# A change to a kernel

A Trainium2 kernel in Tile for eight cores. Each change is traced through the code before it is run; then its result is given, and at the end why.

## The inputs

From the reference program:

~~~python
kernel_name = 'mk_early_fusion_d1_tok_img1024_r4_e53ca8'
~~~

The reference program's inputs, by name, type and shape, before any split over the cores:

~~~text
x: bfloat16 [16, 3, 96, 96]
txt: bfloat16 [16, 32, 256]
L0_tok_cls_token: bfloat16 [1, 1, 256]
L0_tok_cls_pos_embedding: bfloat16 [1, 1, 256]
L0_tok_ln1_g: bfloat16 [768]
L0_tok_ln1_b: bfloat16 [768]
L0_tok_W: bfloat16 [768, 256]
L0_tok_bias: bfloat16 [256]
L0_tok_ln2_g: bfloat16 [256]
L0_tok_ln2_b: bfloat16 [256]
L0_attn_wq: bfloat16 [256, 256]
L0_attn_wk: bfloat16 [256, 256]
L0_attn_wv: bfloat16 [256, 256]
L0_attn_wo: bfloat16 [256, 256]
L0_ffn_gate_w: bfloat16 [8, 256]
L0_ffn_beta: bfloat16 [8]
L0_ffn_gate_proj_w: bfloat16 [8, 256, 512]
L0_ffn_up_proj_w: bfloat16 [8, 256, 512]
L0_ffn_down_proj_w: bfloat16 [8, 512, 256]
L0_ffn_shared_gate_w: bfloat16 [1, 256, 512]
L0_ffn_shared_up_w: bfloat16 [1, 256, 512]
L0_ffn_shared_down_w: bfloat16 [1, 512, 256]
~~~

## The kernel

This version passes the check below.

~~~python
import numpy as np
import concourse.bass as bass
import concourse.tile as tile
from concourse import mybir
from concourse.kernels.custom_comms.operand import DstId, remote_transfer
from concourse.libnrt import PhysicalAddress, get_dma_mask_from_physical, logical_to_physical_core_id
ACT = mybir.ActivationFunctionType
ALU = mybir.AluOpType
AX = mybir.AxisListType
BF = mybir.dt.bfloat16
F32 = mybir.dt.float32
FH = mybir.dt.float16
T = 69
NP = 36
EPS = 1e-5
def input_shard_spec():
    eight = ("core_a", "core_b", "hbm")
    return {"x": (eight, None, None, None), "txt": (eight, None, None)}
def _tables():
    bf = mybir.dt.np(BF)
    def pack(items, rows):
        cols, parts, pos = {}, [], 0
        for name, arr in items:
            full = np.zeros((rows, arr.shape[1]), np.float32)
            full[: arr.shape[0]] = arr
            cols[name] = (pos, arr.shape[1])
            parts.append(full)
            pos += arr.shape[1]
        return np.concatenate(parts, 1), cols
    eye = np.eye(128, dtype=np.float32)
    rot = np.zeros((128, 128), np.float32)
    for i in range(0, 128, 2):
        rot[i + 1, i] = -1.0
        rot[i, i + 1] = 1.0
    m8 = np.zeros((128, 8), np.float32)
    for h in range(8):
        m8[16 * h : 16 * h + 16, h] = 1
    rep = np.zeros((16, 2, 3, 112), np.float32)
    for s_ in range(2):
        for c in range(3):
            for p in range(16):
                rep[p, s_, c, 64 * s_ + 16 * c + p] = 1
    ca, cola = pack([("M8", m8), ("IR", np.concatenate([eye, rot], 1))], 128)
    selh = np.zeros((2, 77, T), np.float32)
    for b in range(2):
        selh[b, 68, 0:NP] = 1
        selh[b, 64, NP] = selh[b, 65, NP] = 1
        for i in range(32):
            selh[b, 32 * b + i, 37 + i] = 1
    selg = np.zeros((77, 100), np.float32)
    selg[67] = 1
    selb = np.zeros((77, 100), np.float32)
    selb[66] = 1
    selt = np.zeros((77, 8), np.float32)
    for i in range(8):
        selt[69 + i, i] = 1
    seqpos = np.concatenate([np.arange(1, 37), [0], np.arange(37, 69)])
    mq = np.where(seqpos[None, :] > seqpos[:, None], -1e30, 0.0).astype(np.float32)
    mk = np.ascontiguousarray(mq.T)
    omega = 1.0 / 10000.0 ** (np.arange(64, dtype=np.float64) / 63)
    y, x = np.meshgrid(np.arange(6), np.arange(6), indexing="ij")
    y = y.reshape(-1)[:, None] * omega[None]
    x = x.reshape(-1)[:, None] * omega[None]
    pe = np.concatenate([np.sin(x), np.cos(x), np.sin(y), np.cos(y)], 1).astype(np.float32)
    peh = pe.astype(bf).astype(np.float32)
    cb, colb = pack(
        [("SELH0", selh[0]), ("SELH1", selh[1]), ("SELG", selg), ("SELB", selb), ("SELT", selt), ("MQ", mq), ("MK", mk),
         ("PEH", peh), ("PEL", pe - peh)], 77)
    freqs = 1.0 / 10000.0 ** (np.arange(0, 16, 2, dtype=np.float64) / 16)
    ang = seqpos[:, None] * freqs[None, :]
    cos = np.repeat(np.cos(ang), 2, axis=1).T
    sin = np.repeat(np.sin(ang), 2, axis=1).T
    cs = np.stack([np.tile(cos, (8, 1)), np.tile(sin, (8, 1))], 1)
    cs = np.concatenate([cs.reshape(128, -1), eye[:, :T]], 1)
    return rep.reshape(16, -1).astype(bf), ca.astype(bf), cola, cb.astype(bf), colb, cs.astype(np.float32)
def _to_rank0(arm, buf, src, sem):
    rank = arm.logical % 8
    node = arm.node_id_4 & 1
    first = (arm.logical - rank) % 128
    here = logical_to_physical_core_id(first + rank, node, trn_type="TRN2")
    there = logical_to_physical_core_id(first, node, trn_type="TRN2")
    pa = PhysicalAddress.from_phys(there)
    return remote_transfer(
        dst_ids=[DstId(rid=pa.rid, pnc=pa.pnc)],
        dma_engine_mask=get_dma_mask_from_physical(here, there),
        remote_sem=sem,
        src=src,
        dst=buf[:, rank],
    )
def _arrivals(arm):
    node = arm.node_id_4 & 1
    phys = [logical_to_physical_core_id(i, node, trn_type="TRN2") for i in range(8)]
    return sum(get_dma_mask_from_physical(p, phys[0]).bit_count() for p in phys[1:])
def kernel(tc, ins, outs):
    nc = tc.nc
    rep, ca, cola, cb_, colb, cs = _tables()
    rdram = nc.inline_tensor(rep, name="ktab_r")
    adram = nc.inline_tensor(ca, name="ktab_a")
    bdram = nc.inline_tensor(cb_, name="ktab_b")
    fdram = nc.inline_tensor(cs, name="ktab_f")
    mm = nc.tensor.matmul
    V_, A_, G_ = nc.vector, nc.scalar, nc.gpsimd
    def bc(ap, shape):
        return ap.broadcast_to(shape)
    with tc.sbuf_pool(name="sb", bufs=1) as sb:
        def S(shape, name, dt=BF):
            return sb.tile(shape, dt, name=name)
        X = S([112, 128, 16], "X")
        Xb = X[:].rearrange("p (b t) j -> p b t j", b=2)
        Wt = S([112, 8, 256], "Wt")
        gb1 = S([16, 2, 48], "gb1")
        R = S([16, 2, 3, 112], "R")
        A = S([128, ca.shape[1]], "A")
        B = S([77, cb_.shape[1]], "B")
        CSt = S([128, 3, T], "CSt", F32)
        tt = S([77, 256], "tt")
        betab = S([T, 8], "betab")
        dum = S([128, 512], "dum")
        ones = S([128, 1], "ones")
        V_.memset(dum[:], 0.0)
        V_.memset(X[32:64, 0:100], 0.0)
        V_.memset(ones[:], 1.0)
        V_.memset(Wt[32:64], 0.0)
        V_.memset(X[:, 36:64], 0.0)
        def load_x(eng, b, c):
            eng.dma_start(
                out=X[16 * c : 16 * c + 16, 64 * b : 64 * b + 36, :].rearrange("p (g w) j -> p g (w j)", w=6),
                in_=ins["x"][b, c].rearrange("(h p) w -> p h w", p=16),
            )
        Wsrc = ins["L0_tok_W"][:, :].rearrange("(p s q c) d -> s c p q d", p=16, s=2, q=8, c=3)
        def load_w(eng, s, c):
            eng.dma_start(out=Wt[64 * s + 16 * c : 64 * s + 16 * c + 16], in_=Wsrc[s, c])
        load_x(nc.gpsimd, 0, 2)
        load_x(nc.gpsimd, 1, 2)
        nc.gpsimd.dma_start(out=gb1[:, 0], in_=ins["L0_tok_ln1_g"][:].rearrange("(p f) -> p f", p=16))
        nc.gpsimd.dma_start(out=gb1[:, 1], in_=ins["L0_tok_ln1_b"][:].rearrange("(p f) -> p f", p=16))
        nc.gpsimd.dma_start(out=R[:].rearrange("p s c d -> p (s c d)"), in_=rdram[:, :])
        load_w(nc.sync, 0, 0)
        load_w(nc.scalar, 0, 1)
        load_x(nc.sync, 0, 0)
        load_x(nc.scalar, 0, 1)
        load_x(nc.sync, 1, 0)
        load_x(nc.scalar, 1, 1)
        load_w(nc.sync, 1, 0)
        load_w(nc.scalar, 1, 1)
        load_w(nc.sync, 0, 2)
        load_w(nc.scalar, 1, 2)
        nc.scalar.preload_act_table_set("natural_log_exp_and_others")
        nc.gpsimd.dma_start(out=A[:], in_=adram[:, :])
        nc.gpsimd.dma_start(out=tt[66:67], in_=ins["L0_tok_bias"][:].unsqueeze(0))
        nc.gpsimd.dma_start(out=tt[67:68], in_=ins["L0_tok_ln2_g"][:].unsqueeze(0))
        nc.gpsimd.dma_start(out=tt[68:69], in_=ins["L0_tok_ln2_b"][:].unsqueeze(0))
        nc.gpsimd.dma_start(out=tt[65:66], in_=ins["L0_tok_cls_pos_embedding"][0])
        nc.gpsimd.dma_start(out=tt[64:65], in_=ins["L0_tok_cls_token"][0])
        nc.sync.dma_start(out=B[:], in_=bdram[:, :])
        nc.sync.dma_start(out=tt[0:64], in_=ins["txt"][:, :, :].rearrange("b t d -> (b t) d"))
        wraw = {}
        for n in "kqvo":
            wraw[n] = S([128, 2, 256], "wraw_" + n)
            nc.sync.dma_start(out=wraw[n][:], in_=ins["L0_attn_w" + n][:, :].rearrange("(o p) i -> p o i", p=128))
        nc.gpsimd.dma_start(out=tt[69:77], in_=ins["L0_ffn_gate_w"][:, :])
        nc.gpsimd.dma_start(out=CSt[:].rearrange("p a t -> p (a t)"), in_=fdram[:, :])
        nc.gpsimd.dma_start(out=betab[:], in_=ins["L0_ffn_beta"][:].partition_broadcast(T))
        wg, wu, wd = [], [], []
        for e in range(9):
            if e == 0:
                gsrc, usrc, dsrc = (ins["L0_ffn_shared_%s_w" % n][0] for n in ("gate", "up", "down"))
            else:
                gsrc, usrc, dsrc = (ins["L0_ffn_%s_proj_w" % n][e - 1] for n in ("gate", "up", "down"))
            g = S([128, 2, 512], "wg%d" % e)
            u = S([128, 2, 512], "wu%d" % e)
            d = S([128, 4, 256], "wd%d" % e)
            nc.sync.dma_start(out=g[:], in_=gsrc.rearrange("(k p) m -> p k m", p=128))
            nc.sync.dma_start(out=u[:], in_=usrc.rearrange("(k p) m -> p k m", p=128))
            nc.sync.dma_start(out=d[:], in_=dsrc.rearrange("(m p) h -> p m h", p=128))
            wg.append(g)
            wu.append(u)
            wd.append(d)
        def ka(name, rows=128):
            p, n = cola[name]
            return A[0:rows, p : p + n]
        def kb(name, rows=77):
            p, n = colb[name]
            return B[0:rows, p : p + n]
        I128 = ka("IR")[:, 0:128]
        IR = ka("IR")
        I69 = ka("IR", T)[:, 0:T]
        I69F = CSt[0:T, 2]
        epsc = S([128, 1], "epsc", F32)
        V_.memset(epsc[:], EPS)
        mhalf = S([T, 1], "mhalf", F32)
        V_.memset(mhalf[:], -0.5)
        onef = S([1, 1], "onef", F32)
        V_.memset(onef[:], 1.0)
        V = [S([T, 16, 17], "V%d" % b, FH) for b in range(2)]
        every = [S([T, 8, 256], "every%d" % b) for b in range(2)]
        GX = S([112, 128, 8], "GX")
        GL = S([112, 128, 8], "GL")
        X2 = S([112, 128, 8], "X2")
        M8 = S([128, 8, T], "M8", FH)
        def gap(t):
            return t[:].rearrange("p (b t) j -> p b t j", b=2)[:, :, 36:64]
        def act(t):
            return t[:].rearrange("p (b t) j -> p b t j", b=2)[:, :, 0:36]
        for t in (GX, GL, X2):
            V_.memset(gap(t), 0.0)
        for b in range(2):
            G_.memset(V[b][:], 1.0)
            G_.memset(every[b][:], 0.0)
        with tc.psum_pool(name="pa", bufs=1) as ps:
            def P1(shape, name):
                return ps.tile(shape, F32, name=name, tag="one", bufs=7)
            man = tc.manual_schedule(engines={mybir.EngineType.PE, mybir.EngineType.DVE, mybir.EngineType.Activation})
            man.__enter__()
            def rstd_of(out, var, eps, power=-0.5):
                A_.activation(out, var, ACT.Ln, bias=eps)
                A_.activation(out, out, ACT.Exp, scale=power)
            def dummy(n):
                for i in range(n):
                    mm(dps[:, 0:256], lhsT=dum[:, 0:128], rhs=dum[:, 0:256], start=True, stop=True)
            dps = ps.tile([128, 512], F32, name="dps", tag="acc", bufs=1)
            dummy(16)
            gbp = P1([112, 2, 8], "gbp")
            gbv = gb1[:].rearrange("p i (s q c) -> p i s q c", s=2, c=3)
            for s_ in range(2):
                for c in range(3):
                    mm(gbp[:], lhsT=R[:, s_, c], rhs=gbv[:, :, s_, :, c], start=(s_ + c == 0), stop=(s_ + c == 3))
            gbb = S([112, 2, 8], "gbb")
            gbf = S([112, 8], "gbf", F32)
            V_.tensor_copy(gbb[:], gbp[:])
            V_.tensor_copy(gbf[:], gbp[:, 0])
            for b in range(2):
                V_.tensor_copy(Xb[64:112, b, 0:36, 0:8], Xb[0:48, b, 0:36, 8:16])
            V_.tensor_tensor(act(GX), Xb[:, :, 0:36, 0:8], bc(gbb[:, 0:1].unsqueeze(1), [112, 2, 36, 8]), op=ALU.mult)
            for k in range(8):
                V_.scalar_tensor_tensor(
                    act(GL)[:, :, :, k], Xb[:, :, 0:36, k], gbf[:, k : k + 1], act(GX)[:, :, :, k], op0=ALU.mult, op1=ALU.subtract
                )
            A_.activation(act(X2), Xb[:, :, 0:36, 0:8], ACT.Square)
            zt = P1([100, 256], "zt")
            z = zt[:]
            gct = P1([100, 2, 256], "gct")
            gc = gct[:]
            hpt = P1([T, 2, 256], "hpt")
            hp = hpt[:]
            g2 = P1([100, 256], "g2")
            dummy(3)
            for k in range(8):
                mm(gc[:, 0], lhsT=bc(gbb[:, 0, k : k + 1], [112, 100]), rhs=Wt[:, k], start=(k == 0), stop=(k == 7))
            sr = P1([1, 2, 128], "sr")
            for i, src in ((0, X), (1, X2)):
                for k in range(8):
                    mm(sr[:, i, 0:100], lhsT=ones[0:112], rhs=src[:, 0:100, k], start=(k == 0), stop=(k == 7))
            srow = S([1, 2, 128], "srow", F32)
            A_.activation(srow[:, :, 0:100], sr[:, :, 0:100], ACT.Copy)
            for k in range(8):
                mm(gc[:, 1], lhsT=bc(gbb[:, 1, k : k + 1], [112, 100]), rhs=Wt[:, k], start=(k == 0), stop=False)
            st1 = P1([100, 2], "st1")
            for i in range(2):
                mm(st1[:, i : i + 1], lhsT=srow[:, i, 0:100], rhs=onef[:], start=True, stop=True)
            mm(gc[:, 1], lhsT=kb("SELB"), rhs=tt[0:77], start=False, stop=True)
            for k in range(8):
                mm(z, lhsT=GX[:, 0:100, k], rhs=Wt[:, k], start=(k == 0), stop=False)
            for k in range(8):
                mm(z, lhsT=GL[:, 0:100, k], rhs=Wt[:, k], start=False, stop=(k == 7))
            mm(g2[:], lhsT=kb("SELG"), rhs=tt[:], start=True, stop=True)
            for b in range(2):
                mm(hp[:, b], lhsT=kb("SELH%d" % b), rhs=tt[:], start=True, stop=False, skip_group_check=True)
                mm(hp[0:36, b], lhsT=I69[0:36, 0:36], rhs=kb("PEH", 36), start=False, stop=False, skip_group_check=True)
                mm(hp[0:36, b], lhsT=I69[0:36, 0:36], rhs=kb("PEL", 36), start=False, stop=True, skip_group_check=True)
            negmu = S([100, 1], "negmu", F32)
            musq = S([100, 1], "musq", F32)
            var1 = S([100, 1], "var1", F32)
            std1 = S([100, 1], "std1", F32)
            epst = S([100, 1], "epst", F32)
            V_.tensor_scalar(negmu[:], st1[:, 0:1], -1.0 / 768, None, op0=ALU.mult)
            V_.tensor_tensor(musq[:], negmu[:], negmu[:], op=ALU.mult)
            V_.scalar_tensor_tensor(var1[:], st1[:, 1:2], 1.0 / 768, musq[:], op0=ALU.mult, op1=ALU.subtract)
            rstd_of(std1[:], var1[:], epsc[0:100], 0.5)
            V_.tensor_scalar(epst[:], var1[:], EPS, EPS, op0=ALU.add, op1=ALU.mult)
            tc_ = S([100, 256], "tc_", F32)
            t2 = S([100, 256], "t2", F32)
            A_.activation(tc_[:], gc[:, 1], ACT.Copy, scale=std1[:])
            V_.scalar_tensor_tensor(tc_[:], gc[:, 0], negmu[:], tc_[:], op0=ALU.mult, op1=ALU.add)
            V_.tensor_tensor(t2[:], tc_[:], z, op=ALU.add)
            wqk = S([128, 2, 2, 2, 2, 128], "wqk")
            wv = S([128, 2, 256], "wv")
            wo = S([128, 2, 256], "wo")
            gT = S([128, 2, 8], "gT")
            def prep_qk(i, ic, copy):
                p = P1([128, 2, 2, 128], "wp")
                for o in range(2):
                    mm(p[:, o], lhsT=wraw["qk"[i]][:, o, 128 * ic : 128 * ic + 128], rhs=IR, start=True, stop=True)
                copy(wqk[:, ic, i], p[:].rearrange("p o r d -> p r o d"))
            def prep_vo(n, dst, copy):
                p = P1([128, 2, 256], "wp")
                for ic in range(2):
                    for o in range(2):
                        mm(
                            p[:, ic, 128 * o : 128 * o + 128],
                            lhsT=wraw[n][:, o, 128 * ic : 128 * ic + 128],
                            rhs=I128,
                            start=True,
                            stop=True,
                        )
                copy(dst[:], p[:])
            def acopy(out, in_):
                A_.activation(out, in_, ACT.Copy)
            h = [S([T, 256], "h%d" % b, F32) for b in range(2)]
            bst = S([100, 6], "bst", F32)
            mv2 = S([100, 2], "mv2", F32)
            rs2 = S([100, 1], "rs2", F32)
            t3 = S([100, 256], "t3", F32)
            for b in range(2):
                A_.activation(h[b][:], hp[:, b], ACT.Copy)
            V_.bn_stats(bst[:], t2[:])
            V_.bn_aggr(mv2[:], bst[:])
            rstd_of(rs2[:], mv2[:, 1:2], epst[:])
            V_.scalar_tensor_tensor(t3[:], t2[:], mv2[:, 0:1], g2[:], op0=ALU.subtract, op1=ALU.mult)
            prep_qk(1, 0, acopy)
            prep_qk(1, 1, acopy)
            G_.tensor_copy(M8[:], bc(ka("M8").unsqueeze(2), [128, 8, T]))
            def LN2(b):
                lo = 64 * b
                V_.scalar_tensor_tensor(
                    h[b][0:36], t3[lo : lo + 36], rs2[lo : lo + 36], hp[0:36, b], op0=ALU.mult, op1=ALU.add
                )
            norms, live = {}, {}
            def LNS(src, name, b, pool=False):
                st = S([T, 6], "%sst_%d" % (name, b), F32)
                mv = S([T, 2], "%smv_%d" % (name, b), F32)
                rs = S([T, 1], "%srs_%d" % (name, b), F32)
                norms[name, b] = mv, rs
                V_.bn_stats(st[:], src[:])
                V_.bn_aggr(mv[:], st[:])
                if pool:
                    V_.tensor_scalar(mv[:, 1:2], mv[:, 1:2], EPS, None, op0=ALU.add)
                    G_.tensor_tensor(rs[:], mv[:, 1:2], mhalf[:], op=ALU.pow)
                else:
                    rstd_of(rs[:], mv[:, 1:2], epsc[0:T])
            def LNA(dst, src, name, b):
                mv, rs = norms[name, b]
                V_.tensor_scalar(dst[:], src[:], mv[:, 0:1], rs[:], op0=ALU.subtract, op1=ALU.mult)
            def FLIP(key, src, n):
                p = live[key] = P1([128, n, T], "flip")
                for k in range(n):
                    mm(p[:, k], lhsT=src[:, 128 * k : 128 * k + 128], rhs=I69F, start=True, stop=True)
            def SPLIT(dst, key, copy=None):
                p = live[key]
                (copy or acopy)(dst[:, 0], p[:])
                V_.tensor_tensor(dst[:, 1], p[:], dst[:, 0], op=ALU.subtract)
            two = range(2)
            xnw = [S([128, 2, 2, T], "xn%d" % b, FH) for b in two]
            xn = [t[:, 0] for t in xnw]
            cbr = [S([128, 8, 70], "cbr%d" % b, FH) for b in two]
            xc = [S([128, 8, 2, 70], "xc%d" % b, FH) for b in two]
            h1 = [S([T, 256], "h1_%d" % b, F32) for b in two]
            xa = [S([T, 256], "xa_%d" % b, F32) for b in two]
            xf = [S([T, 256], "xf_%d" % b, F32) for b in two]
            xaT = [S([128, 2, 2, T], "xaT%d" % b, FH) for b in two]
            rc = [S([128, 2, 4, T], "rc_%d" % b, F32) for b in two]
            qkT = [S([128, 2, 2, T], "qkT%d" % b, FH) for b in two]
            kx = [S([128, 2, 8, T], "kx%d" % b, FH) for b in two]
            negmax = [S([T, 4, 4], "negmax_%d" % b) for b in two]
            PT = [S([T, 4, 4, T], "PT_%d" % b, FH) for b in two]
            On = [S([T, 2, 128], "On_%d" % b, F32) for b in two]
            OT = [S([128, 2, 2, T], "OT_%d" % b, FH) for b in two]
            rec = [S([T, 2, 8], "rec_%d" % b, F32) for b in two]
            def QK(b):
                for r in range(2):
                    qk = live["qk", b, r] = P1([128, 4, T], "qk")
                    for i in (1, 0):
                        for o in range(2):
                            for k in range(2):
                                mm(
                                    qk[:, i * 2 + o],
                                    lhsT=wqk[:, k, i, r, o, :],
                                    rhs=xaT[b][:, 0, k],
                                    start=(k == 0),
                                    stop=(k == 1),
                                )
            def VV(b):
                vp = P1([T, 256], "vp")
                for w in range(2):
                    for k in range(2):
                        mm(vp[:], lhsT=xaT[b][:, w, k], rhs=wv[:, k, :], start=(k + w == 0), stop=(k + w == 2))
                A_.activation(V[b][:, :, 0:16], vp[:].rearrange("t (h d) -> t h d", h=16), ACT.Copy)
            def RC(b, r):
                V_.tensor_tensor(rc[b][:, r], live["qk", b, r][:], bc(CSt[:, r : r + 1], [128, 4, T]), op=ALU.mult)
            def RA(b):
                V_.tensor_tensor(qkT[b][:].rearrange("p i o t -> p (i o) t"), rc[b][:, 0], rc[b][:, 1], op=ALU.add)
            def KX(b, o):
                V_.tensor_tensor(kx[b][:, o], bc(qkT[b][:, 1, o : o + 1], [128, 8, T]), M8[:], op=ALU.mult)
            def SC(b, u):
                sc = live["sc", b, u] = P1([T, 4, T], "sc")
                o, j = u // 2, u % 2
                mm(sc[:], lhsT=I69, rhs=bc(kb("MQ", T).unsqueeze(1), [T, 4, T]), start=True, stop=False)
                mm(sc[:], lhsT=qkT[b][:, 0, o, :], rhs=kx[b][:, o, 4 * j : 4 * j + 4, :], start=False, stop=True)
            def MX(b, u):
                V_.tensor_reduce(negmax[b][:, u], live["sc", b, u][:], axis=AX.X, op=ALU.max, negate=True)
            def ST(b, u):
                sT = live["sT", b, u] = P1([T, 4, T], "sT")
                o, j = u // 2, u % 2
                mm(sT[:], lhsT=I69, rhs=bc(kb("MK", T).unsqueeze(1), [T, 4, T]), start=True, stop=False, skip_group_check=True)
                for hd in range(4):
                    mm(sT[:, hd], lhsT=kx[b][:, o, 4 * j + hd, :], rhs=qkT[b][:, 0, o, :], start=False, stop=False, skip_group_check=True)
                for hd in range(4):
                    mm(sT[:, hd], lhsT=bc(negmax[b][:, u, hd : hd + 1], [T, T]), rhs=I69, start=False, stop=(hd == 3), skip_group_check=True)
            def EX(b, u):
                A_.activation(PT[b][:, u], live["sT", b, u][:], ACT.Exp, scale=0.25)
            def AV(b, u):
                if u % 2 == 0:
                    live["av", b, u // 2] = P1([T, 8, 17], "av")
                av = live["av", b, u // 2]
                for hd in range(4):
                    mm(av[:, 4 * (u % 2) + hd, :], lhsT=PT[b][:, u, hd, :], rhs=V[b][:, 4 * u + hd, :], start=True, stop=True)
            def NM(b, o):
                av = live["av", b, o]
                V_.reciprocal(rec[b][:, o], av[:, :, 16])
                V_.tensor_tensor(
                    On[b][:, o].rearrange("t (h d) -> t h d", h=8),
                    av[:, :, 0:16],
                    bc(rec[b][:, o].unsqueeze(2), [T, 8, 16]),
                    op=ALU.mult,
                )
            def FO(b, o):
                FLIP(("ot", b, o), On[b][:, o], 1)
            def FS(b, o):
                SPLIT(OT[b][:, :, o : o + 1], ("ot", b, o))
            def WO(b):
                wp = live["wo", b] = P1([T, 256], "wop")
                for k in range(2):
                    for w in range(2):
                        mm(wp[:], lhsT=OT[b][:, w, k], rhs=wo[:, k], start=(k + w == 0), stop=(k + w == 2))
            def RES(b):
                V_.tensor_tensor(h1[b][:], live["wo", b][:], h[b][:], op=ALU.add)
            bl = [S([T, 8], "bl_%d" % b, F32) for b in two]
            top = [S([T, 8], "top_%d" % b, F32) for b in two]
            sg = [S([T, 8], "sg_%d" % b, F32) for b in two]
            ce = [S([T, 8], "ce_%d" % b) for b in two]
            def GATE(b):
                lg = live["lg", b] = P1([T, 8], "lg")
                for i in range(2):
                    for k in range(2):
                        mm(lg[:], lhsT=xnw[b][:, i, k], rhs=gT[:, k, :], start=(k + i == 0), stop=(k + i == 2))
            def PICK(b):
                lg = live["lg", b]
                V_.tensor_tensor(bl[b][:], lg[:], betab[:], op=ALU.add)
                if b == 0:
                    A_.activation(sg[b][:], lg[:], ACT.Exp, scale=-1.0)
                else:
                    A_.activation(sg[b][:], lg[:], ACT.Tanh, scale=0.5)
                V_.max(top[b][:], bl[b][:])
                if b == 0:
                    V_.tensor_scalar(sg[b][:], sg[b][:], 1.0, None, op0=ALU.add)
                    V_.reciprocal(sg[b][:], sg[b][:])
                else:
                    V_.tensor_scalar(sg[b][:], sg[b][:], 0.5, 0.5, op0=ALU.mult, op1=ALU.add)
                V_.scalar_tensor_tensor(ce[b][:], bl[b][:], top[b][:, 1:2], sg[b][:], op0=ALU.is_ge, op1=ALU.mult)
            def SPREAD(b):
                for g in range(2):
                    cbp = P1([128, 4, T], "cbp")
                    for e in range(4):
                        mm(cbp[:, e], lhsT=bc(ce[b][:, 4 * g + e : 4 * g + e + 1], [T, 128]), rhs=I69, start=True, stop=True)
                    acopy(cbr[b][:, 4 * g : 4 * g + 4, 0:T], cbp[:])
            def XC(b):
                for g in range(2):
                    V_.tensor_tensor(
                        xc[b][:, 4 * g : 4 * g + 4, :, 0:T],
                        bc(xn[b][:, :, 0:T].unsqueeze(1), [128, 4, 2, T]),
                        bc(cbr[b][:, 4 * g : 4 * g + 4, 0:T].unsqueeze(2), [128, 4, 2, T]),
                        op=ALU.mult,
                    )
            def UP(e, b):
                G, U = P1([128, 4 * T], "G"), P1([128, 4 * T], "U")
                G, U = G[:], U[:]
                for w, dst in ((wg[e], G), (wu[e], U)):
                    for m in range(4):
                        for k in range(2):
                            rhs = xn[b][:, k, 0:T] if e == 0 or w is wg[e] else xc[b][:, e - 1, k, 0:T]
                            mm(dst[:, m * T : m * T + T], lhsT=w[:, k, 128 * m : 128 * m + 128], rhs=rhs, start=(k == 0), stop=(k == 1))
                sl = sb.tile([128, 4 * T], BF, name="sl", tag="sl", bufs=4)
                hh = live["hh", e, b] = sb.tile([128, 4, T], BF, name="hh", tag="hh", bufs=4)
                A_.activation(sl[:], G, ACT.Silu)
                V_.tensor_tensor(hh[:].rearrange("p m t -> p (m t)"), sl[:], U, op=ALU.mult)
            def DOWN(e, b):
                hh = live["hh", e, b]
                for m in range(2):
                    for k in range(4):
                        mm(
                            acc[:, b, m], lhsT=wd[e][:, k, 128 * m : 128 * m + 128], rhs=hh[:, k],
                            start=(e == 0 and b == 0 and k == 0 and m == 0), stop=(e == 8 and k == 3 and m == 1),
                            skip_group_check=True,
                        )
            dummy(8)
            LN2(0)
            LNS(h[0], "a", 0)
            LN2(1)
            prep_qk(0, 0, acopy)
            LNA(xa[0], h[0], "a", 0)
            dummy(6)
            FLIP("xa0", xa[0], 2)
            LNS(h[1], "a", 1)
            SPLIT(xaT[0], "xa0")
            prep_qk(0, 1, acopy)
            LNA(xa[1], h[1], "a", 1)
            QK(0)
            FLIP("xa1", xa[1], 2)
            SPLIT(xaT[1], "xa1")
            RC(0, 0)
            RC(0, 1)
            prep_vo("v", wv, acopy)
            RA(0)
            QK(1)
            KX(0, 0)
            VV(0)
            RC(1, 0)
            SC(0, 0)
            MX(0, 0)
            SC(0, 1)
            KX(0, 1)
            VV(1)
            MX(0, 1)
            RC(1, 1)
            prep_vo("o", wo, acopy)
            ttp = P1([128, 2, 8], "ttp")
            for k in range(2):
                mm(ttp[:, k, :], lhsT=tt[:, 128 * k : 128 * k + 128], rhs=kb("SELT"), start=True, stop=True)
            A_.activation(gT[:], ttp[:], ACT.Copy)
            seq = [(b, u) for b in two for u in range(4)]
            NS = len(seq)
            def pe_step(t):
                if t + 2 < NS:
                    SC(*seq[t + 2])
                if t < NS:
                    ST(*seq[t])
                if 0 <= t - 2 < NS:
                    AV(*seq[t - 2])
            def dve_mx(t):
                if t + 2 < NS:
                    MX(*seq[t + 2])
            def act_ex(t):
                if t < NS:
                    EX(*seq[t])
            pe_step(0); act_ex(0); dve_mx(0); RA(1); KX(1, 0)
            pe_step(1); act_ex(1); dve_mx(1)
            pe_step(2); act_ex(2); dve_mx(2); KX(1, 1)
            pe_step(3); act_ex(3); dve_mx(3); NM(0, 0)
            pe_step(4); FO(0, 0); act_ex(4); FS(0, 0); dve_mx(4)
            pe_step(5); act_ex(5); dve_mx(5); NM(0, 1)
            pe_step(6); FO(0, 1); act_ex(6); FS(0, 1)
            pe_step(7); WO(0); act_ex(7); NM(1, 0); RES(0); LNS(h1[0], "f", 0)
            pe_step(8); FO(1, 0); FS(1, 0);
            pe_step(9); NM(1, 1); LNA(xf[0], h1[0], "f", 0)
            dummy(4)
            FO(1, 1); FS(1, 1)
            FLIP("xf0", xf[0], 2)
            SPLIT(xnw[0], "xf0")
            WO(1)
            RES(1)
            GATE(0)
            LNS(h1[1], "f", 1, pool=True)
            PICK(0)
            nc.scalar.preload_act_table_set("silu_and_others")
            co_ = tc.collective(replica_groups=[list(range(8))], shared_outs=[e[:] for e in every], sems=2)
            co = co_.__enter__()
            acc = ps.tile([128, 2, 2, T], F32, name="acc", tag="acc", bufs=1)
            UP(0, 0)
            SPREAD(0)
            XC(0)
            UP(1, 0)
            DOWN(0, 0)
            LNA(xf[1], h1[1], "f", 1)
            FLIP("xf1", xf[1], 2)
            UP(2, 0)
            SPLIT(xnw[1], "xf1")
            DOWN(1, 0)
            GATE(1)
            UP(3, 0)
            PICK(1)
            DOWN(2, 0)
            SPREAD(1)
            UP(0, 1)
            XC(1)
            DOWN(3, 0)
            order = [(4, 0), (1, 1), (5, 0), (2, 1), (6, 0), (3, 1), (7, 0), (4, 1), (8, 0), (5, 1), (6, 1), (7, 1), (8, 1)]
            prev = (0, 1)
            for unit in order:
                UP(*unit)
                DOWN(*prev)
                prev = unit
            DOWN(*prev)
            out = outs[0][:, :, :].rearrange("(r b) t d -> b t r d", b=2)
            man.__exit__(None, None, None)
            for b in range(2):
                h2 = S([128, 2, T], "h2_%d" % b, FH)
                A_.activation(h2[:], acc[:, b], ACT.Copy)
                fo = P1([T, 256], "fo")
                for m in range(2):
                    mm(fo[:, 128 * m : 128 * m + 128], lhsT=h2[:, m], rhs=I128, start=True, stop=True)
                V_.tensor_tensor(every[b][:, 0], fo[:], h1[b][:], op=ALU.add)
                for arm in tc.SwitchCoreId([mybir.EngineType.Pool], n=512):
                    if arm.logical % 8:
                        co.remote_dma_fused([_to_rank0(arm, every[b], every[b][:, 0], co.sems[b].sem)])
                    else:
                        co.wait_entry_barrier(synchronizes=[every[b][:]])
                        co.wait_inc(co.sems[b], _arrivals(arm), acquire=[every[b][:]])
                dst = out[b]
                for lo, hi, at, eng in ((0, 36, 1, nc.sync), (36, 37, 0, nc.scalar), (37, 69, 37, nc.gpsimd)):
                    eng.dma_start(out=dst[at : at + hi - lo], in_=every[b][lo:hi])
            co_.__exit__(None, None, None)
~~~

## The check

Each version is built for the chip and then run in the instruction-level simulator with its race detector on. The run must end, and the outputs must be finite and agree with the reference within bounds. A version can fail by a data race, a semaphore race, a deadlock, NaN or inf, wrong values, a read of memory that it has not written, or a refusal by the build. The simulator fills memory that was never written with NaN and refuses most reads of bytes that still belong to an earlier tile. Tile gives a tile its slot at its first write; tiles of one tag take their slots in the order in which the code first writes them, while other ready work may be reordered; a deadlock over slots is found when the kernel is built.

## Change 1, to the kernel above

~~~diff
--- before.py
+++ after.py
@@ -145,7 +145,7 @@
         load_w(nc.scalar, 1, 1)
         load_w(nc.sync, 0, 2)
         load_w(nc.scalar, 1, 2)
-        nc.scalar.preload_act_table_set("natural_log_exp_and_others")
+        nc.scalar.preload_act_table_set("exp_and_others")
         nc.gpsimd.dma_start(out=A[:], in_=adram[:, :])
         nc.gpsimd.dma_start(out=tt[66:67], in_=ins["L0_tok_bias"][:].unsqueeze(0))
         nc.gpsimd.dma_start(out=tt[67:68], in_=ins["L0_tok_ln2_g"][:].unsqueeze(0))
@@ -188,8 +188,10 @@
         I69F = CSt[0:T, 2]
         epsc = S([128, 1], "epsc", F32)
         V_.memset(epsc[:], EPS)
-        mhalf = S([T, 1], "mhalf", F32)
+        mhalf = S([128, 1], "mhalf", F32)
+        phalf = S([128, 1], "phalf", F32)
         V_.memset(mhalf[:], -0.5)
+        V_.memset(phalf[:], 0.5)
         onef = S([1, 1], "onef", F32)
         V_.memset(onef[:], 1.0)
         V = [S([T, 16, 17], "V%d" % b, FH) for b in range(2)]
@@ -212,9 +214,9 @@
                 return ps.tile(shape, F32, name=name, tag="one", bufs=7)
             man = tc.manual_schedule(engines={mybir.EngineType.PE, mybir.EngineType.DVE, mybir.EngineType.Activation})
             man.__enter__()
-            def rstd_of(out, var, eps, power=-0.5):
-                A_.activation(out, var, ACT.Ln, bias=eps)
-                A_.activation(out, out, ACT.Exp, scale=power)
+            def rstd_of(out, var, eps, power=None):
+                n = out.partition_size()
+                G_.scalar_tensor_tensor(out, var, eps, power or mhalf[0:n], op0=ALU.add, op1=ALU.pow)
             def dummy(n):
                 for i in range(n):
                     mm(dps[:, 0:256], lhsT=dum[:, 0:128], rhs=dum[:, 0:256], start=True, stop=True)
@@ -248,9 +250,12 @@
             for k in range(8):
                 mm(gc[:, 0], lhsT=bc(gbb[:, 0, k : k + 1], [112, 100]), rhs=Wt[:, k], start=(k == 0), stop=(k == 7))
             sr = P1([1, 2, 128], "sr")
-            for i, src in ((0, X), (1, X2)):
-                for k in range(8):
-                    mm(sr[:, i, 0:100], lhsT=ones[0:112], rhs=src[:, 0:100, k], start=(k == 0), stop=(k == 7))
+            for k in range(8):
+                mm(sr[:, 0, 0:100], lhsT=ones[0:112], rhs=X[:, 0:100, k], start=(k == 0), stop=(k == 7))
+            for k in range(8):
+                mm(z, lhsT=GX[:, 0:100, k], rhs=Wt[:, k], start=(k == 0), stop=False)
+            for k in range(8):
+                mm(sr[:, 1, 0:100], lhsT=ones[0:112], rhs=X2[:, 0:100, k], start=(k == 0), stop=(k == 7))
             srow = S([1, 2, 128], "srow", F32)
             A_.activation(srow[:, :, 0:100], sr[:, :, 0:100], ACT.Copy)
             for k in range(8):
@@ -259,8 +264,6 @@
             for i in range(2):
                 mm(st1[:, i : i + 1], lhsT=srow[:, i, 0:100], rhs=onef[:], start=True, stop=True)
             mm(gc[:, 1], lhsT=kb("SELB"), rhs=tt[0:77], start=False, stop=True)
-            for k in range(8):
-                mm(z, lhsT=GX[:, 0:100, k], rhs=Wt[:, k], start=(k == 0), stop=False)
             for k in range(8):
                 mm(z, lhsT=GL[:, 0:100, k], rhs=Wt[:, k], start=False, stop=(k == 7))
             mm(g2[:], lhsT=kb("SELG"), rhs=tt[:], start=True, stop=True)
@@ -276,7 +279,7 @@
             V_.tensor_scalar(negmu[:], st1[:, 0:1], -1.0 / 768, None, op0=ALU.mult)
             V_.tensor_tensor(musq[:], negmu[:], negmu[:], op=ALU.mult)
             V_.scalar_tensor_tensor(var1[:], st1[:, 1:2], 1.0 / 768, musq[:], op0=ALU.mult, op1=ALU.subtract)
-            rstd_of(std1[:], var1[:], epsc[0:100], 0.5)
+            rstd_of(std1[:], var1[:], epsc[0:100], phalf[0:100])
             V_.tensor_scalar(epst[:], var1[:], EPS, EPS, op0=ALU.add, op1=ALU.mult)
             tc_ = S([100, 256], "tc_", F32)
             t2 = S([100, 256], "t2", F32)
@@ -326,18 +329,14 @@
                     h[b][0:36], t3[lo : lo + 36], rs2[lo : lo + 36], hp[0:36, b], op0=ALU.mult, op1=ALU.add
                 )
             norms, live = {}, {}
-            def LNS(src, name, b, pool=False):
+            def LNS(src, name, b):
                 st = S([T, 6], "%sst_%d" % (name, b), F32)
                 mv = S([T, 2], "%smv_%d" % (name, b), F32)
                 rs = S([T, 1], "%srs_%d" % (name, b), F32)
                 norms[name, b] = mv, rs
                 V_.bn_stats(st[:], src[:])
                 V_.bn_aggr(mv[:], st[:])
-                if pool:
-                    V_.tensor_scalar(mv[:, 1:2], mv[:, 1:2], EPS, None, op0=ALU.add)
-                    G_.tensor_tensor(rs[:], mv[:, 1:2], mhalf[:], op=ALU.pow)
-                else:
-                    rstd_of(rs[:], mv[:, 1:2], epsc[0:T])
+                rstd_of(rs[:], mv[:, 1:2], epsc[0:T])
             def LNA(dst, src, name, b):
                 mv, rs = norms[name, b]
                 V_.tensor_scalar(dst[:], src[:], mv[:, 0:1], rs[:], op0=ALU.subtract, op1=ALU.mult)
@@ -446,16 +445,9 @@
             def PICK(b):
                 lg = live["lg", b]
                 V_.tensor_tensor(bl[b][:], lg[:], betab[:], op=ALU.add)
-                if b == 0:
-                    A_.activation(sg[b][:], lg[:], ACT.Exp, scale=-1.0)
-                else:
-                    A_.activation(sg[b][:], lg[:], ACT.Tanh, scale=0.5)
+                A_.activation(sg[b][:], lg[:], ACT.Tanh, scale=0.5)
                 V_.max(top[b][:], bl[b][:])
-                if b == 0:
-                    V_.tensor_scalar(sg[b][:], sg[b][:], 1.0, None, op0=ALU.add)
-                    V_.reciprocal(sg[b][:], sg[b][:])
-                else:
-                    V_.tensor_scalar(sg[b][:], sg[b][:], 0.5, 0.5, op0=ALU.mult, op1=ALU.add)
+                V_.tensor_scalar(sg[b][:], sg[b][:], 0.5, 0.5, op0=ALU.mult, op1=ALU.add)
                 V_.scalar_tensor_tensor(ce[b][:], bl[b][:], top[b][:, 1:2], sg[b][:], op0=ALU.is_ge, op1=ALU.mult)
             def SPREAD(b):
                 for g in range(2):
@@ -548,20 +540,23 @@
             pe_step(3); act_ex(3); dve_mx(3); NM(0, 0)
             pe_step(4); FO(0, 0); act_ex(4); FS(0, 0); dve_mx(4)
             pe_step(5); act_ex(5); dve_mx(5); NM(0, 1)
-            pe_step(6); FO(0, 1); act_ex(6); FS(0, 1)
-            pe_step(7); WO(0); act_ex(7); NM(1, 0); RES(0); LNS(h1[0], "f", 0)
-            pe_step(8); FO(1, 0); FS(1, 0);
+            pe_step(6); dummy(1); FO(0, 1); act_ex(6); FS(0, 1)
+            pe_step(7); dummy(1); WO(0); act_ex(7); RES(0); NM(1, 0); LNS(h1[0], "f", 0)
+            nc.scalar.preload_act_table_set("silu_and_others")
+            pe_step(8); FO(1, 0); FS(1, 0)
+            dummy(2)
             pe_step(9); NM(1, 1); LNA(xf[0], h1[0], "f", 0)
             dummy(4)
             FO(1, 1); FS(1, 1)
+            dummy(4)
             FLIP("xf0", xf[0], 2)
             SPLIT(xnw[0], "xf0")
             WO(1)
+            dummy(3)
             RES(1)
+            LNS(h1[1], "f", 1)
             GATE(0)
-            LNS(h1[1], "f", 1, pool=True)
             PICK(0)
-            nc.scalar.preload_act_table_set("silu_and_others")
             co_ = tc.collective(replica_groups=[list(range(8))], shared_outs=[e[:] for e in every], sems=2)
             co = co_.__enter__()
             acc = ps.tile([128, 2, 2, T], F32, name="acc", tag="acc", bufs=1)
~~~

### Trace

1. The hunks, in order.
 - First preload: table-set name changes to `"exp_and_others"`.
 - `mhalf` grows to [128,1] F32; a new `phalf` [128,1] is set to 0.5.
 - `rstd_of` becomes one `G_.scalar_tensor_tensor(... op0=ALU.add, op1=ALU.pow)`; the default exponent is `mhalf[0:n]`.
 - The eight `GX` matmuls into `z` move between the two halves of `sr`.
 - The `std1` call passes `phalf[0:100]`.
 - `LNS` loses its `pool` branch.
 - `PICK` uses Tanh for both batches.
 - Extra `dummy` calls write `dps` (tag "acc"); `RES(0)` moves before `NM(1, 0)`; the silu preload moves up after `act_ex(7)`; `LNS(h1[1])` moves before `GATE(0)`.

2. Table sets: does any activation lose its function? `ACT.Ln` was called only in `rstd_of` and is gone. Up to `act_ex(7)` the functions are Copy, Square and Exp. The last `EX` is t = 7, since `if t < NS` has NS = 8, and the new silu preload follows `act_ex(7)` on Activation, which is manually ordered. After it come Copy, Tanh and Silu; the old `PICK(0)` Exp, which would now come after that preload, is gone. The Trainium skill's ScalarE activation page says the back end puts a load before each activation that needs one, so a set lacking Tanh would cost a load only.

3. New constants: who writes `phalf` and `mhalf`? `V_.memset(mhalf[:], -0.5)` and `V_.memset(phalf[:], 0.5)` cover all 128 partitions, before the first reader. Growth is 4 bytes or so per partition plus padding; no space sum is needed. The DVE-to-Pool dependency is tracked by Tile.

4. Pool operands: are all in SBUF with matching shapes? First call: out `std1` [100,1], var `var1` [100,1], scalar `epsc[0:100]`, tensor `phalf[0:100]`. Second: out `rs2` [100,1], var `mv2[:, 1:2]`, scalar `epst` [100,1], exponent `mhalf[0:100]` because `n = out.partition_size()` gives 100. LNS: `rs` [69,1], `mv[:, 1:2]`, `epsc[0:69]`, `mhalf[0:69]`. All are F32 SBUF tiles starting at partition 0, none in PSUM, which Pool cannot reach. Pow on Pool is already in the passing code, as `G_.tensor_tensor(... op=ALU.pow)`. The three-operand form with a pointer scalar on Pool is new; the Trainium skill does not say whether Pool takes it, and no printed line forbids it. The same holds for the method `partition_size` and for `power or ...` on an access pattern. This stays a residual build risk.

5. Operand order: (in0 op0 scalar) op1 in1. The DVE use `(st1 * 1/768) - musq` fixes that order. So the Pool instruction gives (var + eps) ** power, i.e. (var + eps)^0.5 for `std1` and ^-0.5 elsewhere, the same as exp(power * ln(var + eps)). Could the base be zero or negative? Rows 36..63 are gap rows: X is zeroed there, so var1 = 0 and the base is 1e-5. For `rs2`, epst in those rows is 1e-5 * 1e-5 = 1e-10, positive, and the bn variance is non-negative. Real rows have positive variance. No NaN arises from pow.

6. Pool ordering: can the Pool pow stall in a circle? The first waits `var1`, which waits `st1`, then `srow`. `M8`'s copy on Pool needs only the A load. Consumers are `tc_` on Activation (std1), `LN2` on DVE (rs2) and `LNA` (rs). In the manual DVE order, `LN2(0)`, `bn_stats`, `bn_aggr`, `LN2(1)`, `LNA`: each Pool result depends on DVE instructions earlier than its consumer. Consecutive Pool instructions share no written data except constants, and each row stays with one core, so the cross-core hazard has no victim.

7. Moved `z` matmuls: does the interleaving spoil an accumulation? `z`, `sr`, `gc` and `st1` are separate tiles of tag "one", each padded to a bank. `sr[:, 0]` runs k = 0..7 and stops; `z` starts at k = 0 of GX and stays open; `sr[:, 1]` starts, clearing bits only in the `sr` bank and leaving the data of `sr[:, 0]` in place; GL then adds eight times into `z` with stop at k = 7. By the PSUM page of the Trainium skill, a start clears one bank's bits, so `z` keeps its own. `GX` is written over columns 0..35 and 64..99 and zeroed in the gap, earlier on DVE, so the earlier read has its bytes.

8. Slot order: first writes are now gbp, gct, sr, zt, st1, g2, hpt, seven tiles for seven slots. Previously zt and st1 were swapped. The next, `wp`, is the eighth and takes a released slot: gbp is done after `gbf`, and sr after `srow`. The DVE and Activation chain to those readers needs no `wp`, so there is no cycle.

9. `RES(0)` before `NM(1, 0)`: does DVE wait on a PE instruction that needs `NM`? `RES(0)` needs `WO(0)`, placed in step 7 after ST(1,3), AV(1,1) and `dummy(1)`. `WO(0)` needs `OT[0]` from `FS(0, 1)`, whose DVE half is issued in step 6. Only `FO(1, 0)`, in step 8, needs `NM(1, 0)`. Slots near there: sT for units 6 and 7, av for (1,0), wop, av for (1,1), flip: six, below seven, each with a reader already on its way. That closes the deadlock question.

10. `dummy` calls: "acc" has one slot. `dps` holds it until the last dummy, `dummy(3)` before `RES(1)`. The `acc` tile is first written in `DOWN(0, 0)`, later. The dummy operand `dum` is zeroed and `dps` is never read. No late dummy remains after `acc`.

11. `PICK(0)`: 0.5 * tanh(0.5 x) + 0.5 equals sigmoid(x), as batch 1 already computes. Selection still uses `bl`, unchanged. `LNS(h1[1])` before `GATE(0)` touches DVE and Pool, while `GATE(0)` is PE and needs `xnw[0]`, split earlier. `LNA(xf[1])` still follows both. `norms["f", 1]` is set before its read.

12. Weighing: no race, slot cycle, stale read or value change appears. The riskiest new access is the Pool `scalar_tensor_tensor`; its operands, `epsc`, `phalf`, `mhalf` and the statistics, are SBUF tiles written before use, and pow on Pool is already present. What remains is possible build refusal of that form, which no line supports. The forecast is a pass.

Verdict before the run: it passes the check (chance of passing: 77 in 100).

### Result

The version was refused by the build.

~~~text
ValueError: I-347: Engine Pool is invalid for TensorScalarPtr instruction. Must be DVE. A scalar_tensor_tensor runs only on the Vector engine (DVE), and the compiler refuses the program. Use nc.vector.scalar_tensor_tensor
~~~

## Trying a fix

I-347 says that TensorScalarPtr is invalid on engine Pool and that scalar_tensor_tensor runs only on DVE. The only such call on Pool is the new body of `rstd_of`, `G_.scalar_tensor_tensor(out, var, eps, ...)`. It serves `std1`, `rs2` and every `LNS`, so one line sets off the refusal. Step 4 of the trace left this form open as a build risk. The operands are not at fault. A repair can supply (var + eps) ** power on Pool in forms it accepts, without writing `var`, because `epst` reads `var1` after `std1` is computed. Two `tensor_tensor` instructions do that: an add of the [n,1] `eps` into `out`, then a pow in place, the form the passing kernel used. Patching `rstd_of` mends all callers and keeps Ln and Exp out.

~~~diff
--- before.py
+++ after.py
@@ -217,5 +217,6 @@
             def rstd_of(out, var, eps, power=None):
                 n = out.partition_size()
-                G_.scalar_tensor_tensor(out, var, eps, power or mhalf[0:n], op0=ALU.add, op1=ALU.pow)
+                G_.tensor_tensor(out, var, eps, op=ALU.add)
+                G_.tensor_tensor(out, out, power or mhalf[0:n], op=ALU.pow)
             def dummy(n):
                 for i in range(n):
~~~

Both instructions take three [n,1] F32 operands in SBUF that start at partition 0, so each row stays with one Pool core and Tile tracks the in-place dependency. No tile and no PSUM slot is added, and each base is positive. The refusal came before the rest of the change was judged, so a slot cycle or a fault in the moved matmuls could still show. Steps 7 to 10 find none, which leaves a pass likely. Chance of passing: 85 in 100.

The patched version passed the check.

The run confirms that the build accepts the add and the in-place pow as `tensor_tensor` on Pool and that the outputs agree; the patched version was not run on a chip. The patch cures the fault for the check and gives up only the single instruction. "the form the passing kernel used" fits the opcode, not the in-place write: there `rs` was written from `mv[:, 1:2]`. The other hunks passed together, none proven alone.

## Why change 1 failed

The deciding rule comes from the build's message: a `scalar_tensor_tensor` is accepted on the Vector engine only, whatever its operands, shapes or arithmetic. The passing kernel was protected because every `scalar_tensor_tensor` in it stands on `V_`, while its `pool` branch added `EPS` on DVE and gave Pool only a `tensor_tensor` with `pow`.

On a chip. The build refuses this version, so no program exists and nothing reaches a chip.

The trace in hindsight. Step 4 named the right instruction and rightly left it open, but did not settle it: "no printed line forbids it", and "This stays a residual build risk". Step 12 went wrong: it turned that silence into a forecast of a pass, with "which no line supports". The printed code gave a warning: every `scalar_tensor_tensor` before the change is on `V_`, and the passing `pool` branch used two instructions, with only `tensor_tensor` on Pool. That pattern suggests the limit without proving it; the limit itself is a rule of the build.

Step 6 holds for the version it traces: with the single-instruction `rstd_of`, consecutive Pool instructions share no written data. It does not carry over to the patched version, whose second instruction reads `out` from the first. There each row stays on the same partition and so with the same core. Step 8's seven slots and step 5's values, 1e-5 and 1e-10, recount correctly.

To carry over. When a change moves an instruction to Pool, check that the instruction itself is allowed there; an ALU operation accepted in `tensor_tensor` says nothing about `scalar_tensor_tensor`, which the build takes only on the Vector engine.
